# A change to a kernel

A Trainium2 kernel in Tile. Each change is traced through the code before it is run; then its result is given, and at the end why.

## The inputs

From the reference program:

~~~python
kernel_name = 'mk_conv_preact_d2_conv_nhwc128_59e05d'
~~~

The reference program's inputs, by name, type and shape:

~~~text
x: float32 [1, 256, 256, 128]
L0_conv_kv_x: float32 [1, 256, 256, 128]
L0_conv_mask_bias: float32 [1, 256, 1, 1, 256]
L0_conv_triangle_bias: float32 [1, 1, 4, 256, 256]
L0_conv_wq: float32 [4, 32, 128]
L0_conv_wk: float32 [4, 32, 128]
L0_conv_wv: float32 [4, 32, 128]
L0_conv_wg: float32 [4, 32, 128]
L0_conv_bg: float32 [4, 32]
L0_conv_wo: float32 [128, 128]
L0_conv_bo: float32 [128]
L1_conv_in_proj_w: float32 [512, 128]
L1_conv_conv_w: float32 [256, 1, 3, 3]
L1_conv_conv_b: float32 [256]
L1_conv_x_proj_w: float32 [4, 40, 256]
L1_conv_dt_proj_w: float32 [4, 256, 8]
L1_conv_dt_proj_b: float32 [4, 256]
L1_conv_A_logs: float32 [1024, 16]
L1_conv_Ds: float32 [1024]
L1_conv_norm_g: float32 [256]
L1_conv_norm_b: float32 [256]
L1_conv_out_proj_w: float32 [128, 256]
~~~

## The kernel

This version passes the check below. Parts that the changes do not touch are left out, as marked.

~~~python
from contextlib import ExitStack
import concourse.bass as bass
import concourse.tile as tile
from concourse import mybir
from concourse.masks import make_identity
from concourse._compat import with_exitstack
F32 = mybir.dt.float32
AF = mybir.ActivationFunctionType
ALU = mybir.AluOpType
AX = mybir.AxisListType
PSUM = bass.MemoryType.PSUM
DRAM = bass.MemoryType.DRAM
P = 128
N = 256
C = 128
NB = N // P
H, CH = 4, 32
RG = 4
EPS = 1e-5
D = 256
ND = D // P
ST = 16
R = 8
K = 4
LR = 4
T = LR * N
NCHK = N // LR
QT = T // 512
TB = T // P
GS = 8
def _group_norm_scale(nc, pool, psum, stats, gmat, eps, tag):
    mv = pool.tile([P, 2], F32, tag="gn_mv", name=f"mv_{tag}")
    nc.vector.bn_aggr(mv, stats)
    ps = psum.tile([P, 512], F32, tag="m", name=f"gps_{tag}")
    nc.tensor.matmul(ps[:, 0:1], gmat, mv[:, 0:1], start=True, stop=True)
# ... lines 36 to 38 left out
    nc.vector.tensor_sub(dlt[:, 0:1], mv[:, 0:1], mr[:, 0:1])
    nc.vector.tensor_mul(dlt[:, 0:1], dlt[:, 0:1], dlt[:, 0:1])
    nc.vector.tensor_add(dlt[:, 0:1], dlt[:, 0:1], mv[:, 1:2])
    ps2 = psum.tile([P, 512], F32, tag="m", name=f"gps2_{tag}")
    nc.tensor.matmul(ps2[:, 0:1], gmat, dlt[:, 0:1], start=True, stop=True)
    nc.vector.tensor_scalar(dlt[:, 1:2], ps2[:, 0:1], eps, None, ALU.add)
# ... lines 45 to 47 left out
def _normalise(nc, out, in_, mr):
    nc.vector.tensor_scalar(out, in_, mr[:, 0:1], mr[:, 1:2], ALU.subtract, ALU.mult)
def _layer0(tc, ctx, const, ident, gmat, vec, a, x1):
# ... lines 51 to 53 left out
    NG = N // RG
    BPG = RG * NB
    keep = ctx.enter_context(tc.tile_pool(name="l0keep", bufs=1))
    ld = ctx.enter_context(tc.tile_pool(name="l0ld", bufs=3))
    wk = ctx.enter_context(tc.tile_pool(name="l0wk", bufs=2))
    hp = ctx.enter_context(tc.tile_pool(name="l0head", bufs=5))
    ps_s = ctx.enter_context(tc.tile_pool(name="l0ps_s", bufs=3, space=PSUM))
    ps_m = ctx.enter_context(tc.tile_pool(name="l0ps_m", bufs=5, space=PSUM))
    def tokens(src, g):
        return src[g * RG : (g + 1) * RG].rearrange("r (b p) c -> p (r b) c", p=P)
    wT = {}
    for w in ("wq", "wk", "wv", "wg", "wo"):
        raw = ld.tile([P, C], F32, tag="wraw", name=f"raw_{w}")
        src = a[f"L0_conv_{w}"]
        nc.sync.dma_start(raw, src if w == "wo" else src.rearrange("h d c -> (h d) c"))
        pt = ps_m.tile([P, 512], F32, tag="m", name=f"pt_{w}")
        nc.tensor.transpose(pt[:, 0:P], raw, ident)
        wT[w] = keep.tile([P, P], F32, tag=w, name=f"{w}T")
        nc.scalar.copy(wT[w], pt[:, 0:P])
# ... lines 73 to 77 left out
    tri = keep.tile([P, NB, H, N], F32, tag="tri", name="tri")
    for b in range(NB):
# ... lines 80 to 83 left out
    st0 = keep.tile([P, N * N // 512, 6], F32, tag="st0", name="st0")
    for g in range(NG):
        xt = ld.tile([P, BPG, C], F32, tag="xt", name=f"xs_{g}")
        nc.sync.dma_start(xt, tokens(x, g))
        for j in range(BPG // 4):
            pt = ps_m.tile([P, 512], F32, tag="m", name=f"xsp_{g}_{j}")
            for i in range(4):
                nc.tensor.transpose(pt[:, i * P : (i + 1) * P], xt[:, 4 * j + i, :], ident)
            nc.vector.bn_stats(st0[:, g * (BPG // 4) + j, :], pt)
    mr0 = _group_norm_scale(nc, const, ps_m, st0.rearrange("p s f -> p (s f)"), gmat, EPS, "x")
    st1 = keep.tile([P, N * N // 512, 6], F32, tag="st1", name="st1")
    scale = 1.0 / float(CH) ** 0.5
    def project(g, st):
        xt = ld.tile([P, BPG, C], F32, tag="xt", name=f"xt_{g}")
        nc.sync.dma_start(xt, tokens(x, g))
        kt = ld.tile([P, BPG, C], F32, tag="kt", name=f"kt_{g}")
        nc.sync.dma_start(kt, tokens(kv, g))
        mk = ld.tile([P, RG, N], F32, tag="mk", name=f"mk_{g}")
        msrc = a["L0_conv_mask_bias"][0, g * RG : (g + 1) * RG, 0, 0, :]
        nc.sync.dma_start(mk, msrc.partition_broadcast(P))
        yield
        xn = wk.tile([P, RG * N], F32, tag="xn", name=f"xn_{g}")
        kvT = wk.tile([P, RG * N], F32, tag="kvT", name=f"kvT_{g}")
        for j in range(BPG // 4):
            cols = slice(j * 512, (j + 1) * 512)
            pt = []
            for src in (xt, kt):
                pt.append(ps_m.tile([P, 512], F32, tag="m", name=f"tp_{g}_{j}"))
                for i in range(4):
                    nc.tensor.transpose(pt[-1][:, i * P : (i + 1) * P], src[:, 4 * j + i, :], ident)
            yield
            _normalise(nc, xn[:, cols], pt[0], mr0)
            nc.scalar.copy(kvT[:, cols], pt[1])
        qT = wk.tile([P, RG * N], F32, tag="qT", name=f"qT_{g}")
        kT = wk.tile([P, RG * N], F32, tag="kT", name=f"kT_{g}")
        gT = wk.tile([P, RG * N], F32, tag="gT", name=f"gT_{g}")
        v = wk.tile([P, BPG, C], F32, tag="v", name=f"v_{g}")
        for j in range(BPG // 4):
            cols = slice(j * 512, (j + 1) * 512)
            pq = ps_m.tile([P, 512], F32, tag="m", name=f"pq_{g}_{j}")
            nc.tensor.matmul(pq, wT["wq"], xn[:, cols], start=True, stop=True)
            pk = ps_m.tile([P, 512], F32, tag="m", name=f"pk_{g}_{j}")
            nc.tensor.matmul(pk, wT["wk"], kvT[:, cols], start=True, stop=True)
            yield
            nc.vector.tensor_scalar(qT[:, cols], pq, scale, None, ALU.mult)
            nc.scalar.copy(kT[:, cols], pk)
        pend = []
        for j in range(BPG // 4):
            pv = ps_m.tile([P, 512], F32, tag="m", name=f"pv_{g}_{j}")
# ... lines 133 to 138 left out
            pend.append(pv)
        yield
        for j, pv in enumerate(pend):
            nc.scalar.copy(v[:, 4 * j : 4 * j + 4, :].rearrange("p t e -> p (t e)"), pv)
        pend = []
        for j in range(BPG // 4):
            pg = ps_m.tile([P, 512], F32, tag="m", name=f"pg_{g}_{j}")
            nc.tensor.matmul(pg, wT["wg"], xn[:, j * 512 : (j + 1) * 512], start=True, stop=True)
            pend.append(pg)
        yield
        for j, pg in enumerate(pend):
            nc.scalar.activation(gT[:, j * 512 : (j + 1) * 512], pg, AF.Sigmoid, bias=vec["bg"])
        x1t = wk.tile([P, BPG, C], F32, tag="x1t", name=f"x1t_{g}")
        st.update(xt=xt, mk=mk, qT=qT, kT=kT, gT=gT, v=v, x1t=x1t)
    def scores(g, r, h, st, row):
        if h == 0:
            row["rs"] = hp.tile([P, NB, H], F32, tag="rs", name=f"rs_{g}_{r}")
            bias = wk.tile([P, NB * H, N], F32, tag="bias", name=f"bias_{g}_{r}")
            nc.gpsimd.tensor_tensor(
                bias, tri.rearrange("p b h k -> p (b h) k"),
                st["mk"][:, r : r + 1, :].to_broadcast([P, NB * H, N]), ALU.add,
            )
            row["bias"] = bias.rearrange("p (b h) k -> p b h k", h=H)
        hs = slice(h * CH, (h + 1) * CH)
        s_ps = ps_s.tile([P, NB, N], F32, tag="s", name=f"s_{g}_{r}_{h}")
        for b in range(NB):
            nc.tensor.matmul(
                s_ps[:, b, :],
                st["qT"][hs, r * N + b * P : r * N + (b + 1) * P],
                st["kT"][hs, r * N : (r + 1) * N],
                start=True, stop=True,
            )
        s = hp.tile([P, NB, N], F32, tag="s", name=f"ss_{g}_{r}_{h}")
        nc.vector.tensor_tensor(s, s_ps, row["bias"][:, :, h, :], ALU.add)
        nm = hp.tile([P, NB], F32, tag="nm", name=f"nm_{g}_{r}_{h}")
        nc.vector.tensor_reduce(nm, s, AX.X, ALU.max, negate=True)
        for b in range(NB):
            nc.scalar.activation(
                s[:, b, :], s[:, b, :], AF.Exp, bias=nm[:, b : b + 1],
# ... lines 178 to 180 left out
    def turn(g, r, h, row):
        s = row.pop(h)
        pT = ps_s.tile([P, NB, N], F32, tag="s", name=f"pT_{g}_{r}_{h}")
        for kb in range(NB):
            for b in range(NB):
                nc.tensor.transpose(
                    pT[:, kb, b * P : (b + 1) * P], s[:, b, kb * P : (kb + 1) * P], ident
                )
        e = hp.tile([P, NB, N], F32, tag="e", name=f"e_{g}_{r}_{h}")
        if h % 2 == 0:
            nc.vector.tensor_copy(e, pT)
        else:
            nc.scalar.copy(e, pT)
        row[("e", h)] = e
    def product(g, r, h, st, row):
        if h == 0:
            row["po"] = ps_m.tile([P, NB, C], F32, tag="m", name=f"po_{g}_{r}")
        e, po = row.pop(("e", h)), row["po"]
        hs = slice(h * CH, (h + 1) * CH)
        for b in range(NB):
            for kb in range(NB):
                nc.tensor.matmul(
                    po[:, b, hs],
                    e[:, kb, b * P : (b + 1) * P],
                    st["v"][:, r * NB + kb, hs],
                    start=kb == 0, stop=kb == NB - 1,
                )
    def end_row(g, r, st, row):
        xt, gT, x1t, rs, po = st["xt"], st["gT"], st["x1t"], row["rs"], row["po"]
        nc.vector.reciprocal(rs, rs)
        o = hp.tile([P, NB, C], F32, tag="o", name=f"o_{g}_{r}")
        nc.vector.tensor_tensor(
            o.rearrange("p b (h d) -> p (b h) d", h=H),
            po.rearrange("p b (h d) -> p (b h) d", h=H),
            rs.rearrange("p b h -> p (b h)").unsqueeze(2).to_broadcast([P, NB * H, CH]),
            ALU.mult,
        )
        yield
        pot = ps_m.tile([P, N], F32, tag="m", name=f"pot_{g}_{r}")
        for b in range(NB):
            nc.tensor.transpose(pot[:, b * P : (b + 1) * P], o[:, b, :], ident)
        yield
        og = hp.tile([P, N], F32, tag="og", name=f"og_{g}_{r}")
        nc.vector.tensor_tensor(og, pot, gT[:, r * N : (r + 1) * N], ALU.mult)
        yield
        pout = ps_m.tile([P, NB, C], F32, tag="m", name=f"pout_{g}_{r}")
        for b in range(NB):
            nc.tensor.matmul(pout[:, b, :], og[:, b * P : (b + 1) * P], wT["wo"], start=True, stop=False)
            nc.tensor.matmul(pout[:, b, :], ones, bo, start=False, stop=True)
        yield
        nc.vector.tensor_tensor(
            x1t[:, r * NB : (r + 1) * NB, :], pout, xt[:, r * NB : (r + 1) * NB, :], ALU.add
        )
        if r < RG - 1:
            return
        nc.gpsimd.dma_start(tokens(x1, g), x1t)
        yield
        for j in range(BPG // 4):
            pt = ps_m.tile([P, 512], F32, tag="m", name=f"x1p_{g}_{j}")
            for i in range(4):
                nc.tensor.transpose(pt[:, i * P : (i + 1) * P], x1t[:, 4 * j + i, :], ident)
            yield
            nc.vector.bn_stats(st1[:, g * (BPG // 4) + j, :], pt)
    units = [(g, r, h) for g in range(NG) for r in range(RG) for h in range(H)]
    AHEAD = 3
    groups = [{} for _ in range(NG)]
    rows = {}
    running = {}
    def drain(gen):
        for _ in gen:
            pass
    running["project"] = project(0, groups[0])
    tails = []
    for i in range(len(units) + AHEAD):
        if i < len(units):
            g, r, h = units[i]
            if r == 0 and h == 0:
                drain(running["project"])
                running["project"] = project(g + 1, groups[g + 1]) if g + 1 < NG else iter(())
            if h == 0:
                rows[g, r] = {}
            scores(g, r, h, groups[g], rows[g, r])
        if i >= AHEAD - 1 and i - AHEAD + 1 < len(units):
            g, r, h = units[i - AHEAD + 1]
            turn(g, r, h, rows[g, r])
        if i >= AHEAD:
            g, r, h = units[i - AHEAD]
            product(g, r, h, groups[g], rows[g, r])
            if h == H - 1:
                for t in tails:
                    drain(t)
                tails = [end_row(g, r, groups[g], rows.pop((g, r)))]
        for t in (*tails, running["project"]):
            next(t, None)
    for t in tails:
        drain(t)
    return _group_norm_scale(nc, const, ps_m, st1.rearrange("p s f -> p (s f)"), gmat, EPS, "x1")
# ... lines 278 to 283 stand in the diff
    wz = const.tile([P, ND, P], F32, tag="wz", name="wz")
    xpw = const.tile([P, K, ND, R + 2 * ST], F32, tag="xpw", name="xpw")
    dtw = const.tile([R, K, ND, P], F32, tag="dtw", name="dtw")
    dD = const.tile([P, ND, P], F32, tag="dD", name="dD")
    woT = const.tile([P, ND, C], F32, tag="woT", name="woT")
    negA = const.tile([P, K * ND, ST], F32, tag="negA", name="negA")
    eps = const.tile([P, 1], F32, tag="eps", name="eps")
    nc.vector.memset(eps, EPS)
    nmr = const.tile([P, 1], F32, tag="nmr", name="nmr")
    nc.vector.tensor_scalar(nmr, mr[:, 0:1], mr[:, 1:2], -1.0, ALU.mult, ALU.mult)
    with tc.tile_pool(name="l1w", bufs=2) as wp, tc.tile_pool(name="l1wps", bufs=4, space=PSUM) as wps:
        def transposed(dst, src, rows):
            pt = wps.tile([P, 512], F32, tag="w", name="wt_ps")
            nc.tensor.transpose(pt[0 : src.shape[1], 0:rows], src, ident[0:rows, 0:rows])
            nc.scalar.copy(dst, pt[0 : src.shape[1], 0:rows])
        win = wp.tile([P, 2 * ND, C], F32, tag="win", name="win")
        nc.sync.dma_start(win, a["L1_conv_in_proj_w"].rearrange("(j p) c -> p j c", p=P))
        cw = wp.tile([P, ND, 9], F32, tag="cw", name="cw")
        nc.sync.dma_start(cw, a["L1_conv_conv_w"].rearrange("(j p) o u v -> p j (o u v)", p=P))
        for j in range(ND):
            for t in range(9):
                wt = wp.tile([P, C], F32, tag="wt", name=f"wt_{j}_{t}")
                nc.vector.tensor_scalar(wt, win[:, j, :], cw[:, j, t : t + 1], None, ALU.mult)
                transposed(wtap[:, j, t, :], wt, P)
            transposed(wz[:, j, :], win[:, ND + j, :], P)
        xraw = wp.tile([R + 2 * ST, K, D], F32, tag="xraw", name="xraw")
        nc.sync.dma_start(xraw, a["L1_conv_x_proj_w"].rearrange("k r d -> r k d"))
        draw = wp.tile([P, K * ND, R], F32, tag="draw", name="draw")
        nc.sync.dma_start(draw, a["L1_conv_dt_proj_w"].rearrange("k (j p) r -> p (k j) r", p=P))
        oraw = wp.tile([C, D], F32, tag="oraw", name="oraw")
        nc.sync.dma_start(oraw, a["L1_conv_out_proj_w"])
        for j in range(ND):
            transposed(woT[:, j, :], oraw[:, j * P : (j + 1) * P], C)
            for k in range(K):
                transposed(xpw[:, k, j, :], xraw[:, k, j * P : (j + 1) * P], R + 2 * ST)
                transposed(dtw[:, k, j, :], draw[:, k * ND + j, :], P)
        araw = wp.tile([P, K * ND, ST], F32, tag="araw", name="araw")
        nc.sync.dma_start(araw, a["L1_conv_A_logs"].rearrange("(j p) s -> p j s", p=P))
        nc.scalar.activation(araw, araw, AF.Exp)
        nc.vector.tensor_scalar(negA, araw, -1.0, None, ALU.mult)
        dsum = wp.tile([P, ND], F32, tag="dsum", name="dsum")
        nc.vector.tensor_reduce(
            dsum, vec["D"].rearrange("p (k j) -> p j k", j=ND), AX.X, ALU.add
        )
        for j in range(ND):
            nc.vector.tensor_scalar(dD[:, j, :], ident, dsum[:, j : j + 1], None, ALU.mult)
# ... lines 330 to 337 stand in the diff
    ps_m = ctx.enter_context(tc.tile_pool(name="l1ps_m", bufs=2, space=PSUM))
    def bank(name):
        return ps_m.tile([P, 512], F32, tag="m", name=name)
    def view(t, order):
        return t if order == 0 else t.rearrange("h w c -> w h c")
    def tok(t, order, r0, r1):
        return view(t, order)[r0:r1].rearrange("r (b p) c -> p r b c", p=P)
    def load_tokens(dst, src, order, r0, r1):
        for b in range(NB):
            nc.sync.dma_start(dst[:, 0 : r1 - r0, b, :], tok(src, order, r0, r1)[:, :, b, :])
    work = [(k, k % 2, c) for k in (0, 2, 1, 3) for c in range(NCHK)]
    hst = [const.tile([P, ND, ST], F32, tag=f"hst{k}", name=f"hst{k}") for k in range(K)]
    for k in range(K):
        nc.vector.memset(hst[k], 0.0)
    xn = const.tile([P, LR + 2, N + 2], F32, tag="xn", name="xn")
    nc.gpsimd.memset(xn, 0.0)
    live = {}
# ... lines 355 to 366 stand in the diff
            xt = p1.tile([P, LR + 1, NB, C], F32, tag="xt", name=f"xt1_{i}")
            load_tokens(xt, x1, o, r0, r1)
            if c == 0:
                nc.gpsimd.memset(xn[:, 0, :], 0.0)
            else:
# ... lines 372 to 379 stand in the diff
                pend = []
                for j, nr in two:
                    pt = bank(f"xtp_{i}_{j}")
                    for q in range(nr):
                        for b in range(NB):
                            nc.tensor.transpose(
                                pt[:, q * N + b * P : q * N + (b + 1) * P], xt[:, j + q, b, :],
# ... lines 387 to 400 stand in the diff
                    pc = bank(f"cv_{i}_{j}_{q}")
# ... lines 402 to 432 stand in the diff
            for j in range(ND):
                nc.tensor.matmul(
                    pq[0 : R + 2 * ST, :], xpw[:, k, j, :], xc[:, j, q * 512 : (q + 1) * 512],
# ... lines 436 to 450 stand in the diff
                pd = bank(f"dp_{i}_{j}_{q}")
                nc.tensor.matmul(
# ... lines 453 to 501 stand in the diff
            for u in range(4):
                nc.tensor.transpose(
# ... lines 504 to 516 stand in the diff
                for u in range(4):
                    nc.tensor.transpose(
# ... lines 519 to 673 stand in the diff
    const = ctx.enter_context(tc.tile_pool(name="const", bufs=1))
    dram = ctx.enter_context(tc.tile_pool(name="dram", bufs=1, space=DRAM))
    x1 = dram.tile([N, N, C], F32, tag="x1", name="x1_d")
    ident = const.tile([P, P], F32, tag="ident", name="ident")
    make_identity(nc, ident)
    gmat = const.tile([P, P], F32, tag="gmat", name="gmat")
    nc.gpsimd.memset(gmat, 0.25)
    g3 = gmat.rearrange("p (g s) -> p g s", s=4)
    nc.gpsimd.affine_select(
        out=g3, in_=g3, compare_op=ALU.is_ge, fill=0.0, base=0,
        pattern=[[-4, P // 4], [0, 4]], channel_multiplier=1,
    )
    nc.gpsimd.affine_select(
        out=g3, in_=g3, compare_op=ALU.is_ge, fill=0.0, base=3,
        pattern=[[4, P // 4], [0, 4]], channel_multiplier=-1,
    )
    rows = [
        ("bg", a["L0_conv_bg"].rearrange("h d -> (h d)").unsqueeze(0)),
        ("dt_b", a["L1_conv_dt_proj_b"].rearrange("k (j p) -> (k j) p", p=P)),
        ("D", a["L1_conv_Ds"].rearrange("(j p) -> j p", p=P)),
        ("norm_g", a["L1_conv_norm_g"].rearrange("(j p) -> j p", p=P)),
        ("norm_b", a["L1_conv_norm_b"].rearrange("(j p) -> j p", p=P)),
        ("conv_b", a["L1_conv_conv_b"].rearrange("(j p) -> j p", p=P)),
    ]
    n_rows = sum(src.shape[0] for _, src in rows)
    vecs = const.tile([P, n_rows], F32, tag="vecs", name="vecs")
    vec = {}
    with tc.tile_pool(name="vraw", bufs=1) as vp, tc.tile_pool(name="vps", bufs=1, space=PSUM) as vps:
        raw = vp.tile([n_rows, P], F32, tag="raw", name="vraw")
        at = 0
        for name, src in rows:
            n = src.shape[0]
            nc.sync.dma_start(raw[at : at + n, :], src)
            vec[name] = vecs[:, at : at + n]
            at += n
        pt = vps.tile([P, 512], F32, tag="v", name="vt_ps")
        nc.tensor.transpose(pt[:, 0:n_rows], raw, ident[0:n_rows, 0:n_rows])
        nc.scalar.copy(vecs, pt[:, 0:n_rows])
    with ExitStack() as l0:
        mr1 = _layer0(tc, l0, const, ident, gmat, vec, a, x1)
    _layer1(tc, ctx, const, dram, ident, vec, mr1, a, x1, out[0])
_INS = [
    "x", "L0_conv_kv_x", "L0_conv_mask_bias", "L0_conv_triangle_bias", "L0_conv_wq", "L0_conv_wk",
    "L0_conv_wv", "L0_conv_wg", "L0_conv_bg", "L0_conv_wo", "L0_conv_bo", "L1_conv_in_proj_w",
    "L1_conv_conv_w", "L1_conv_conv_b", "L1_conv_x_proj_w", "L1_conv_dt_proj_w",
    "L1_conv_dt_proj_b", "L1_conv_A_logs", "L1_conv_Ds", "L1_conv_norm_g", "L1_conv_norm_b",
    "L1_conv_out_proj_w",
]
def kernel(**inputs):
# ... lines 723 to 729 left out
    for name in _INS:
        v = _np.ascontiguousarray(inputs[name])
        arrays[f"in_{name}_dram"] = v
        args[name] = nc.dram_tensor(
            f"in_{name}_dram", v.shape, _mybir.dt.from_np(v.dtype), kind="ExternalInput"
        ).ap()
    out = nc.dram_tensor("out_0_dram", (1, N, N, C), F32, kind="ExternalOutput").ap()
# ... lines 737 to 740 left out
~~~

## The check

Each version is built for the chip and then run in the instruction-level simulator with its race detector on. The run must end, and the outputs must be finite and agree with the reference within bounds. A version can fail by a data race, a semaphore race, a deadlock, NaN or inf, wrong values, a read of memory that it has not written, or a refusal by the build. The simulator fills memory that was never written with NaN and refuses most reads of bytes that still belong to an earlier tile. Tile gives a tile its slot at its first write; tiles of one tag take their slots in the order in which the code first writes them, while other ready work may be reordered; a deadlock over slots is found when the kernel is built.

## Change 1, to the kernel above

~~~diff
--- before.py
+++ after.py
@@ -278,6 +278,7 @@
 def _layer1(tc, ctx, const, dram, ident, vec, mr, a, x1, out):
     nc = tc.nc
     xc_d = [dram.tile([NCHK, P, ND, T], F32, tag=f"xc{o}", name=f"xc_d{o}") for o in range(2)]
+    xcT_d = dram.tile([N, N, D], F32, tag="xcT", name="xcT_d")
     yrow_d = dram.tile([N, N, D], F32, tag="yrow", name="yrow_d")
     ycol_d = dram.tile([N, N, D], F32, tag="ycol", name="ycol_d")
     wtap = const.tile([P, ND, 9, P], F32, tag="wtap", name="wtap")
@@ -330,8 +331,8 @@
     p1 = ctx.enter_context(tc.tile_pool(name="l1p1", bufs=1))
     p2 = ctx.enter_context(tc.tile_pool(name="l1p2", bufs=2))
     p3 = ctx.enter_context(tc.tile_pool(name="l1p3", bufs=3))
-    p4 = ctx.enter_context(tc.tile_pool(name="l1p4", bufs=4))
     ring = ctx.enter_context(tc.tile_pool(name="l1ring", bufs=GS))
+    scaled = ctx.enter_context(tc.tile_pool(name="l1sc", bufs=5))
     bcd = ctx.enter_context(tc.tile_pool(name="l1bcd", bufs=3, space=DRAM))
     ps_s = ctx.enter_context(tc.tile_pool(name="l1ps_s", bufs=2, space=PSUM))
     ps_y = ctx.enter_context(tc.tile_pool(name="l1ps_y", bufs=1, space=PSUM))
@@ -355,12 +356,23 @@
     def chunk(i):
         k, o, c = work[i]
         return k, o, (c if k < 2 else NCHK - 1 - c)
+    SU = ND * ST
+    total = SU * len(work)
+    def token_rows(dst, r0):
+        return dst[r0 : r0 + LR].rearrange("r (b p) d -> p (r b) d", p=P)
     def prep(i):
         k, o, cc = chunk(i)
-        fwd = k < 2
         w = {}
         live[i] = w
-        if fwd:
+        def new_xc():
+            w["xc"] = p1.tile([P, ND, T], F32, tag="xc", name=f"xc_{i}")
+            return w["xc"]
+        def turned(dst, src, name):
+            pt = bank(name)
+            for u in range(4):
+                nc.tensor.transpose(pt[:, u * P : (u + 1) * P], src(u), ident)
+            return lambda: nc.scalar.copy(dst, pt.rearrange("p (u c) -> p u c", c=P) if len(dst.shape) == 3 else pt)
+        if k == 0:
             c = cc
             r0 = 0 if c == 0 else c * LR + 1
             r1 = N if c == NCHK - 1 else (c + 1) * LR + 1
@@ -372,8 +384,7 @@
                 nc.gpsimd.tensor_copy(xn[:, 0:2, :], xn[:, LR : LR + 2, :])
             if c == NCHK - 1:
                 nc.gpsimd.memset(xn[:, LR + 1, :], 0.0)
-            yield
-            yield
+            yield (-8, False)
             base = r0 - (c * LR - 1)
             groups = [(j, min(2, r1 - r0 - j)) for j in range(0, r1 - r0, 2)]
             for two in (groups[0:2], groups[2:]):
@@ -387,14 +398,13 @@
                                 ident,
                             )
                     pend.append((base + j, nr, pt))
-                yield
+                yield (-7, False)
                 for r, nr, pt in pend:
                     nc.scalar.activation(
                         xn[:, r : r + nr, 1 : N + 1],
                         pt[:, 0 : nr * N].rearrange("p (r n) -> p r n", n=N),
                         AF.Identity, bias=nmr, scale=mr[:, 1:2],
                     )
-            xc = None
             for j in range(ND):
                 pend = []
                 for q in range(QT):
@@ -402,31 +412,64 @@
                     for t in range(9):
                         u, v = divmod(t, 3)
                         nc.tensor.matmul(
-                            pc,
-                            wtap[:, j, t if o == 0 else 3 * v + u, :],
-                            xn[:, 2 * q + u : 2 * q + u + 2, v : v + N],
+                            pc, wtap[:, j, t, :], xn[:, 2 * q + u : 2 * q + u + 2, v : v + N],
                             start=t == 0, stop=t == 8,
                         )
-                        if t % 3 == 2:
-                            yield
+                        if t % 3 == 2 and (q, t) != (QT - 1, 8):
+                            yield (-6, False)
                     pend.append((q, pc))
-                if xc is None:
-                    xc = p1.tile([P, ND, T], F32, tag="xc", name=f"xc_{i}")
+                yield (0, True)
+                xc = w["xc"] if j else new_xc()
                 for q, pc in pend:
                     nc.scalar.activation(
                         xc[:, j, q * 512 : (q + 1) * 512], pc, AF.Silu,
                         bias=vec["conv_b"][:, j : j + 1],
                     )
-            yield
             nc.sync.dma_start(xc_d[o][cc], xc)
+            yield (10, False)
+        elif k == 1:
+            yield (0, False)
+            xc = new_xc()
+            for hh in range(2):
+                xs = p1.tile([P, 2, NB, D], F32, tag="xt", name=f"xs_{i}_{hh}")
+                load_tokens(xs, xcT_d, 1, cc * LR + 2 * hh, cc * LR + 2 * hh + 2)
+                yield (3 + 4 * hh, False)
+                pend = [
+                    turned(
+                        xc[:, j, hh * 512 : (hh + 1) * 512],
+                        lambda u: xs[:, u // NB, u % NB, j * P : (j + 1) * P],
+                        f"xsp_{i}_{hh}_{j}",
+                    )
+                    for j in range(ND)
+                ]
+                yield (4 + 4 * hh, False)
+                for f in pend:
+                    f()
+            nc.sync.dma_start(xc_d[o][cc], xc)
+            yield (10, False)
         else:
-            for _ in range(10):
-                yield
-            xc = p1.tile([P, ND, T], F32, tag="xc", name=f"xc_{i}")
+            yield (12 if k == 2 else 6, False)
+            xc = new_xc()
             nc.sync.dma_start(xc, xc_d[o][cc])
-            for _ in range(7):
-                yield
-        w["xc"] = xc
+            yield (14, False)
+            if k == 2:
+                for hh in range(2):
+                    xs = p1.tile([P, 2 * NB, D], F32, tag="xt", name=f"xs_{i}_{hh}")
+                    pend = [
+                        turned(
+                            xs[:, :, j * P : (j + 1) * P],
+                            lambda u: xc[:, j, (4 * hh + u) * P : (4 * hh + u + 1) * P],
+                            f"xsp_{i}_{hh}_{j}",
+                        )
+                        for j in range(ND)
+                    ]
+                    yield (15, False)
+                    for f in pend:
+                        f()
+                    r0 = cc * LR + 2 * hh
+                    nc.sync.dma_start(
+                        xcT_d[r0 : r0 + 2].rearrange("r (b p) d -> p (r b) d", p=P), xs
+                    )
         px = []
         for q in range(QT):
             pq = bank(f"xp_{i}_{q}")
@@ -436,15 +479,14 @@
                     start=j == 0, stop=j == ND - 1,
                 )
             px.append(pq)
-        yield
+        yield (11, False)
         xd = p1.tile([R + 2 * ST, T], F32, tag="xd", name=f"xd_{i}")
         for q in range(QT):
             nc.scalar.copy(xd[:, q * 512 : (q + 1) * 512], px[q][0 : R + 2 * ST, :])
         bc = bcd.tile([2 * ST, T], F32, tag="bc", name=f"bc_{i}")
         nc.sync.dma_start(bc, xd[R : R + 2 * ST, :])
-        w["bc"] = bc.rearrange("(two n) t -> n two t", two=2)
-        dt = p2.tile([P, ND, T], F32, tag="dt", name=f"dt_{i}")
-        w["dt"] = dt
+        w["b"], w["c"] = bc[0:ST], bc[ST : 2 * ST]
+        w["dt"], w["dtu"] = [None] * ND, [None] * ND
         for j in range(ND):
             pend = []
             for q in range(QT):
@@ -453,49 +495,58 @@
                     pd, dtw[:, k, j, :], xd[0:R, q * 512 : (q + 1) * 512], start=True, stop=True
                 )
                 pend.append((q, pd))
-            yield
+            yield (12 if j == 0 else 20, True)
+            pool = p2 if j == 0 else p1
+            dt = pool.tile([P, T], F32, tag=f"dt{j}", name=f"dt_{i}_{j}")
+            w["dt"][j] = dt
             for q, pd in pend:
-                cols = slice(q * 512, (q + 1) * 512)
-                b = vec["dt_b"][:, k * ND + j : k * ND + j + 1]
-                nc.scalar.activation(dt[:, j, cols], pd, AF.Softplus, bias=b)
-        yield
-        dtu = p2.tile([P, ND, T], F32, tag="dtu", name=f"dtu_{i}")
-        nc.gpsimd.tensor_tensor(dtu, dt, xc, ALU.mult)
-        w["dtu"] = dtu
-    def load_bc(i, n):
-        t = ring.tile([P, 2, T], F32, tag="bc", name=f"b_{i}_{n}")
-        nc.sync.dma_start(t, live[i]["bc"][n].partition_broadcast(P))
-        live[i]["b", n] = t
+                nc.scalar.activation(
+                    dt[:, q * 512 : (q + 1) * 512], pd, AF.Softplus,
+                    bias=vec["dt_b"][:, k * ND + j : k * ND + j + 1],
+                )
+            yield (0, False)
+            dtu = pool.tile([P, T], F32, tag=f"dtu{j}", name=f"dtu_{i}_{j}")
+            w["dtu"][j] = dtu
+            nc.gpsimd.tensor_tensor(dtu, dt, xc[:, j, :], ALU.mult)
+            if j == 0:
+                yield (20, False)
+                pt = bank(f"btp_{i}")
+                for t in range(TB):
+                    nc.tensor.transpose(
+                        pt[:, t * (R + ST) : (t + 1) * (R + ST)],
+                        xd[0 : R + ST, t * P : (t + 1) * P], ident[0 : R + ST, 0 : R + ST],
+                    )
+                w["bT"] = p1.tile([P, TB, R + ST], F32, tag="bT", name=f"bT_{i}")
+                nc.scalar.copy(
+                    w["bT"].rearrange("p t n -> p (t n)"), pt[:, 0 : TB * (R + ST)]
+                )
+                w["dtuT"] = p1.tile([P, TB, D], F32, tag="dtuT", name=f"dtuT_{i}")
+            yield (21 if j == 0 else 23, False)
+            pend = [
+                turned(
+                    w["dtuT"][:, 4 * q : 4 * q + 4, j * P : (j + 1) * P],
+                    lambda u: dtu[:, (4 * q + u) * P : (4 * q + u + 1) * P],
+                    f"dtp_{i}_{j}_{q}",
+                )
+                for q in range(QT)
+            ]
+            if j == 0:
+                for f in pend:
+                    f()
+            else:
+                yield (24, False)
+                for f in pend:
+                    f()
     def finish(i):
         k, o, cc = chunk(i)
-        ys = live[i]["ys"]
         r0 = cc * LR
         if k != 3:
-            dst = yrow_d if k != 1 else ycol_d
-            nc.sync.dma_start(
-                dst[r0 : r0 + LR].rearrange("r (b p) d -> p (r b) d", p=P), ys
-            )
-            yield
+            yield (3, False)
+            nc.sync.dma_start(token_rows(yrow_d if k != 1 else ycol_d, r0), live[i]["ys"])
             return
         xt = p1.tile([P, LR + 1, NB, C], F32, tag="xt", name=f"xt3_{i}")
         load_tokens(xt, x1, 1, r0, r0 + LR)
-        yield
-        bs = p1.tile([P, TB, 6], F32, tag="bs", name=f"bs_{i}")
-        mv = p1.tile([P, TB, 2], F32, tag="mv", name=f"mv_{i}")
-        for t in range(TB):
-            nc.vector.bn_stats(bs[:, t, :], ys[:, t, :])
-            nc.vector.bn_aggr(mv[:, t, :], bs[:, t, :])
-            if t % 2 == 1:
-                yield
-        rstd = p1.tile([P, TB, 1], F32, tag="rstd", name=f"rstd_{i}")
-        nc.scalar.activation(rstd, mv[:, :, 1:2], AF.Ln, bias=eps)
-        nc.scalar.activation(rstd, rstd, AF.Exp, scale=-0.5)
-        yield
-        for t in range(TB):
-            nc.gpsimd.tensor_scalar(
-                ys[:, t, :], ys[:, t, :], mv[:, t, 0:1], rstd[:, t, :], ALU.subtract, ALU.mult
-            )
-        xf = xn.rearrange("p r n -> p (r n)")
+        yield (2, False)
         pend = []
         for g in range(2):
             pt = bank(f"x3p_{i}_{g}")
@@ -504,13 +555,45 @@
                     pt[:, u * P : (u + 1) * P], xt[:, 2 * g + u // NB, u % NB, :], ident
                 )
             pend.append(pt)
-        yield
+        yield (3, False)
+        xf = xn.rearrange("p r n -> p (r n)")
         for g, pt in enumerate(pend):
             nc.scalar.activation(
                 xf[:, g * 512 : (g + 1) * 512], pt, AF.Identity, bias=nmr, scale=mr[:, 1:2]
             )
-        yg = p1.tile([P, ND, T], F32, tag="yg", name=f"yg_{i}")
-        for j in range(ND):
+        ys = live[i]["ys"]
+        bs = p1.tile([P, TB, 6], F32, tag="bs", name=f"bs_{i}")
+        mv = p1.tile([P, TB, 2], F32, tag="mv", name=f"mv_{i}")
+        for t in range(TB):
+            nc.vector.bn_stats(bs[:, t, :], ys[:, t, :])
+            nc.vector.bn_aggr(mv[:, t, :], bs[:, t, :])
+            if t == TB // 2 - 1:
+                yield (4, False)
+        yield (5, True)
+        rstd = p1.tile([P, TB, 1], F32, tag="rstd", name=f"rstd_{i}")
+        nc.scalar.activation(rstd, mv[:, :, 1:2], AF.Ln, bias=eps)
+        nc.scalar.activation(rstd, rstd, AF.Exp, scale=-0.5)
+        yield (6, False)
+        mrs = p1.tile([P, TB, 1], F32, tag="mrs", name=f"mrs_{i}")
+        nc.vector.scalar_tensor_tensor(mrs, mv[:, :, 0:1], -1.0, rstd, ALU.mult, ALU.mult)
+        def gate(j):
+            pend = []
+            for q in range(QT):
+                pz = bank(f"z_{i}_{j}_{q}")
+                nc.tensor.matmul(
+                    pz, wz[:, j, :], xf[:, q * 512 : (q + 1) * 512], start=True, stop=True
+                )
+                pend.append((q, pz))
+            return pend
+        def opened(pend):
+            sz = p1.tile([P, T], F32, tag="sz", name=f"sz_{i}")
+            for q, pz in pend:
+                nc.scalar.activation(sz[:, q * 512 : (q + 1) * 512], pz, AF.Silu)
+            return sz
+        yg = wtap.rearrange("p j t c -> p (j t c)")[:, 0 : ND * T].rearrange(
+            "p (j t) -> p j t", j=ND
+        )
+        def normed(j):
             pend = []
             for q in range(QT):
                 pt = bank(f"yt_{i}_{j}_{q}")
@@ -519,155 +602,271 @@
                         pt[:, u * P : (u + 1) * P], ys[:, 4 * q + u, j * P : (j + 1) * P], ident
                     )
                 pend.append((q, pt))
-            yield
+            return pend
+        def scaled_shifted(j, pend):
             for q, pt in pend:
                 nc.scalar.activation(
                     yg[:, j, q * 512 : (q + 1) * 512], pt, AF.Identity,
                     bias=vec["norm_b"][:, j : j + 1], scale=vec["norm_g"][:, j : j + 1],
                 )
-        sz = p1.tile([P, ND, T], F32, tag="sz", name=f"sz_{i}")
-        for j in range(ND):
-            pend = []
-            for q in range(QT):
-                pz = bank(f"z_{i}_{j}_{q}")
-                nc.tensor.matmul(
-                    pz, wz[:, j, :], xf[:, q * 512 : (q + 1) * 512], start=True, stop=True
-                )
-                pend.append((q, pz))
-            yield
-            for q, pz in pend:
-                nc.scalar.activation(sz[:, j, q * 512 : (q + 1) * 512], pz, AF.Silu)
-        yield
-        nc.gpsimd.tensor_tensor(sz, sz, yg, ALU.mult)
-        yield
-        yield
+        z = gate(0)
+        yield (7, False)
+        for t in range(TB):
+            nc.scalar.activation(
+                ys[:, t, :], ys[:, t, :], AF.Identity, bias=mrs[:, t, :], scale=rstd[:, t, :]
+            )
+            if t == TB // 2 - 1:
+                yield (8, False)
+        yield (9, True)
+        sz = opened(z)
+        yg0 = normed(0)
+        yield (10, False)
+        scaled_shifted(0, yg0)
+        yield (11, False)
+        nc.gpsimd.tensor_tensor(yg[:, 0, :], yg[:, 0, :], sz, ALU.mult)
+        z = gate(1)
+        yield (12, True)
+        sz = opened(z)
+        yg1 = normed(1)
+        yield (14, False)
+        scaled_shifted(1, yg1)
+        yield (15, False)
+        nc.gpsimd.tensor_tensor(yg[:, 1, :], yg[:, 1, :], sz, ALU.mult)
+        yield (18, False)
+        pend = []
         for g in range(2):
             po = bank(f"out_{i}_{g}")
             for u in range(4):
                 t = 4 * g + u
                 for j in range(ND):
                     nc.tensor.matmul(
-                        po[:, u * P : (u + 1) * P], sz[:, j, t * P : (t + 1) * P], woT[:, j, :],
+                        po[:, u * P : (u + 1) * P], yg[:, j, t * P : (t + 1) * P], woT[:, j, :],
                         start=j == 0, stop=j == ND - 1,
                     )
-            yield
+            pend.append(po)
+        yield (20, False)
+        for g, po in enumerate(pend):
             rows = xt[:, 2 * g : 2 * g + 2, :, :].rearrange("p r b c -> p (r b c)")
             nc.vector.tensor_tensor(rows, rows, po, ALU.add)
-        yield
+        yield (22, False)
         for b in range(NB):
             nc.sync.dma_start(tok(out, 1, r0, r0 + LR)[:, :, b, :], xt[:, 0:LR, b, :])
     passes = ((0, 0), (0, 1), (1, 1), (1, 0))
-    steps = [(p, g, j, g * GS + m, m) for p, (g, j) in enumerate(passes) for m in range(GS)]
-    units = [(i, *s) for i in range(len(work)) for s in steps]
-    slot, inp = {}, {}
+    def at(u):
+        i, s = divmod(u, SU)
+        p, m = divmod(s, GS)
+        g, j = passes[p]
+        return i, p, g, j, g * GS + m, m
+    slot, decays, inp, states, prod, bt, ct, sc = {}, {}, {}, {}, {}, {}, {}, {}
+    bring = p3
+    def load_b(u):
+        i, p, g, j, n, m = at(u)
+        bt[u] = bring.tile([P, T], F32, tag="b", name=f"b_{u}")
+        nc.sync.dma_start(bt[u], live[i]["b"][n].partition_broadcast(P))
+    def load_c(i, n):
+        ct[i, n] = ring.tile([P, T], F32, tag="c", name=f"c_{i}_{n}")
+        nc.sync.dma_start(ct[i, n], live[i]["c"][n].partition_broadcast(P))
+    def new_slot(u):
+        slot[u] = ps_s.tile([P, T], F32, tag="s", name=f"s_{u}")
+        return slot[u]
     def decay(u):
-        i, p, g, j, n, m = units[u]
-        k = work[i][0]
-        slot[u] = ps_s.tile([P, T], F32, tag="s", name=f"dA_{i}_{n}_{j}")
+        i, p, g, j, n, m = at(u)
+        if u % 4 < 2:
+            decays[u] = new_slot(u)
+        else:
+            decays[u] = p2.tile([P, T], F32, tag="dA", name=f"dA_{u}")
         nc.scalar.activation(
-            slot[u], live[i]["dt"][:, j, :], AF.Exp, scale=negA[:, k * ND + j, n : n + 1]
+            decays[u], live[i]["dt"][j], AF.Exp,
+            scale=negA[:, work[i][0] * ND + j, n : n + 1],
         )
     def feed(u):
-        i, p, g, j, n, m = units[u]
-        inp[u] = p4.tile([P, T], F32, tag="bu", name=f"bu_{i}_{n}_{j}")
-        nc.gpsimd.tensor_tensor(
-            inp[u], live[i]["dtu"][:, j, :], live[i]["b", n][:, 0, :], ALU.mult
+        i, p, g, j, n, m = at(u)
+        inp[u] = p2.tile([P, T], F32, tag="bu", name=f"bu_{u}")
+        nc.gpsimd.tensor_tensor(inp[u], live[i]["dtu"][j], bt.pop(u), ALU.mult)
+    def scale_block(i, n, t):
+        if t == 0:
+            sc[i, n] = scaled.tile([P, TB, D], F32, tag="sc", name=f"sc_{i}_{n}")
+        nc.scalar.mul(
+            sc[i, n][:, t, :], live[i]["dtuT"][:, t, :], live[i]["bT"][:, t, R + n : R + n + 1]
         )
-    def add_tokens(y, src, j, start):
+    def feed_turned(u):
+        i, p, g, j, n, m = at(u)
+        inp[u] = new_slot(u)
+        for t in range(TB):
+            nc.tensor.transpose(
+                inp[u][:, t * P : (t + 1) * P], sc[i, n][:, t, j * P : (j + 1) * P], ident
+            )
+    def add_tokens(y, src, start):
         for q in range(QT):
             nc.tensor.matmul(
-                y[:, 4 * q : 4 * q + 4, :], ident, src[:, 4 * q : 4 * q + 4, j * P : (j + 1) * P],
+                y[:, 4 * q : 4 * q + 4, :], ident, src[:, 4 * q : 4 * q + 4, :],
                 start=start, stop=False,
             )
-    def unit(u, late, sides):
-        i, p, g, j, n, m = units[u]
+    def load_sum(i, j):
         k, o, cc = chunk(i)
-        fwd = k < 2
+        r0 = cc * LR
+        live[i]["yl"] = p1.tile([P, TB, P], F32, tag="yl", name=f"yl_{i}_{j}")
+        yl = live[i]["yl"].rearrange("p (r b) d -> p r b d", b=NB)
+        src = (ycol_d if k == 3 else yrow_d)[:, :, j * P : (j + 1) * P]
+        load_tokens(yl, src, 1 if k == 1 else 0, r0, r0 + LR)
+    late = []
+    def add_up(u):
+        i, p, g, j, n, m = at(u)
+        k = work[i][0]
         w = live[i]
-        if u + 1 < len(units):
-            decay(u + 1)
-        if u + 3 < len(units):
-            feed(u + 3)
-        while late:
-            late.pop()()
-        for s in sides:
-            next(s, None)
-        if m == 0 and p != 2:
-            w["y"] = ps_y.tile([P, TB, P], F32, tag="y", name=f"y_{i}_{p}")
-            if p == 3:
-                add_tokens(w["y"], w["part"], 0, True)
-            elif k == 0:
-                for t in range(TB):
-                    nc.tensor.matmul(
-                        w["y"][:, t, :], w["xc"][:, j, t * P : (t + 1) * P], dD[:, j, :],
-                        start=t % 4 == 0, stop=False,
-                    )
-        y = w["y"]
-        if m == 0 and p >= 2 and k != 0:
-            add_tokens(y, w["yl"], j, False)
-        first = m == 0 and p < 2 and k != 0
+        first = False
+        if m == 0:
+            if p != 2:
+                w["y"] = ps_y.tile([P, TB, P], F32, tag="y", name=f"y_{i}_{p}")
+                if p == 3:
+                    add_tokens(w["y"], w["part"], True)
+                elif k == 2:
+                    for t in range(TB):
+                        nc.tensor.matmul(
+                            w["y"][:, t, :], w["xc"][:, j, t * P : (t + 1) * P], dD[:, j, :],
+                            start=t % 4 == 0, stop=False,
+                        )
+                else:
+                    first = True
+            if p >= 2 and k != 0:
+                add_tokens(w["y"], w["yl"], False)
         last = m == GS - 1 and p != 1
-        a, b = slot.pop(u), inp.pop(u)
-        onpool = m % 4 == 1
-        h = b if onpool else a
-        eng = nc.gpsimd if onpool else nc.vector
-        rev = (lambda x: x) if fwd else (lambda x: x[:, ::-1])
-        nc.vector.tensor_tensor_scan(
-            rev(h), rev(a), rev(b), hst[k][:, j, n : n + 1], ALU.mult, ALU.add
-        )
-        end = T - 1 if fwd else 0
-        hc = p3.tile([P, T], F32, tag="hc", name=f"hc_{i}_{n}_{j}")
-        eng.tensor_tensor(hc, h, w["b", n][:, 1, :], ALU.mult)
-        nc.scalar.copy(hst[k][:, j, n : n + 1], h[:, end : end + 1])
+        hc = prod.pop(u)
         for t in range(TB):
             nc.tensor.matmul(
-                y[:, t, :], hc[:, t * P : (t + 1) * P], ident, is_transpose=True,
+                w["y"][:, t, :], hc[:, t * P : (t + 1) * P], ident, is_transpose=True,
                 start=first and t % 4 == 0, stop=last and t % 4 == 3,
             )
-        if p == 1:
-            load_bc(i, GS + m)
-        if p == 3 and i + 1 < len(work):
-            load_bc(i + 1, m)
-        if p == 0 and m == GS - 1 and k != 0:
-            w["yl"] = p1.tile([P, TB, D], F32, tag="yl", name=f"yl_{i}")
-            r0 = cc * LR
-            yl = w["yl"].rearrange("p (r b) d -> p r b d", b=NB)
-            if k == 1:
-                load_tokens(yl, yrow_d, 1, r0, r0 + LR)
-            else:
-                load_tokens(yl, yrow_d if k == 2 else ycol_d, 0, r0, r0 + LR)
         if last:
             def leave():
                 if p == 0:
                     w["part"] = p1.tile([P, TB, P], F32, tag="part", name=f"part_{i}")
-                    nc.scalar.copy(w["part"], y)
+                    nc.scalar.copy(w["part"], w["y"])
                     return
                 if p == 2:
                     w["ys"] = p1.tile([P, TB, D], F32, tag="ys", name=f"ys_{i}")
-                nc.scalar.copy(w["ys"][:, :, j * P : (j + 1) * P], y)
+                nc.scalar.copy(w["ys"][:, :, j * P : (j + 1) * P], w["y"])
             late.append(leave)
-    def drain(s):
-        for _ in s:
+    def scan(u):
+        i, p, g, j, n, m = at(u)
+        k = work[i][0]
+        rev = (lambda x: x) if k < 2 else (lambda x: x[:, ::-1])
+        a, b = decays.pop(u), inp.pop(u)
+        nc.vector.tensor_tensor_scan(
+            rev(b), rev(a), rev(b), hst[k][:, j, n : n + 1], ALU.mult, ALU.add
+        )
+        states[u] = b
+    def times_c(u):
+        i, p, g, j, n, m = at(u)
+        prod[u] = p3.tile([P, T], F32, tag="hc", name=f"hc_{u}")
+        eng = nc.gpsimd if u % 4 < 2 else nc.vector
+        eng.tensor_tensor(prod[u], states[u], ct[i, n], ALU.mult)
+    def carry(u):
+        i, p, g, j, n, m = at(u)
+        k = work[i][0]
+        end = T - 1 if k < 2 else 0
+        nc.scalar.copy(hst[k][:, j, n : n + 1], states.pop(u)[:, end : end + 1])
+    queue = []
+    def plan(i):
+        for g in range(2):
+            for b, m in enumerate((2, 3, 6, 7)):
+                if g == 0:
+                    s = SU * (i - 1) + (25, 26, 27, 30)[b]
+                else:
+                    s = SU * i + (0, 10, 11, 14)[b]
+                for t in range(TB):
+                    queue.append((s, i, g * GS + m, t))
+    RATE = (2, 3, 2, 4)
+    sides = []
+    class Side:
+        def __init__(self, gen, base):
+            self.gen, self.base, self.on = gen, base, (-99, False)
+    def run_sides(u):
+        taken = False
+        for d in list(sides):
+            s, table = d.on
+            if u - d.base < s or (table and (u % 4 != 1 or taken)):
+                continue
+            taken = taken or table
+            d.on = next(d.gen, None)
+            if d.on is None:
+                sides.remove(d)
+        return taken
+    def run_scaling(u, most):
+        while queue and most and queue[0][0] <= u:
+            scale_block(*queue.pop(0)[1:])
+            most -= 1
+    def step(u):
+        i, s = divmod(u, SU)
+        q = u % 4
+        ok = lambda v: 0 <= v < total
+        if ok(u + 8) and q < 2:
+            load_b(u + 8)
+        if ok(u - 3):
+            vi, p, g, j, n, m = at(u - 3)
+            if p == 1:
+                load_c(vi, GS + m)
+            elif p == 3 and vi + 1 < len(work):
+                load_c(vi + 1, m)
+        if ok(u) and work[i][0] != 0:
+            if s == 9:
+                load_sum(i, 1)
+            elif s == 20:
+                load_sum(i, 0)
+        if ok(u - 1):
+            carry(u - 1)
+        if ok(u + 1) and q in (3, 0):
+            decay(u + 1)
+        if ok(u + 3) and q in (3, 0):
+            decay(u + 3)
+        if ok(u + 3) and q in (1, 2):
+            feed(u + 3)
+        if ok(u + 1) and q in (1, 2):
+            feed_turned(u + 1)
+        if q == 2:
+            while late:
+                late.pop(0)()
+        if s == 0:
+            if ok(u):
+                plan(i + 1) if i + 1 < len(work) else None
+            if 0 < i <= len(work):
+                sides.append(Side(finish(i - 1), SU * i))
+            if i + 1 < len(work) and work[i + 1][0] != 0:
+                sides.append(Side(prep(i + 1), SU * i))
+        if s == SU - 10 and i + 2 < len(work) and work[i + 2][0] == 0:
+            sides.append(Side(prep(i + 2), SU * (i + 1)))
+        taken = run_sides(u)
+        if ok(u):
+            run_scaling(u, 1 if taken else RATE[s // GS])
+        for v in {0: (u - 3, u - 2), 1: (u - 2,), 2: (u - 2,), 3: ()}[q]:
+            if ok(v):
+                add_up(v)
+        if ok(u):
+            scan(u)
+            times_c(u)
+    def whole(gen):
+        for _ in gen:
             pass
     with tc.manual_schedule():
-        drain(prep(0))
+        whole(prep(0))
+        plan(0)
+        for u in (0, 1, 4, 5):
+            load_b(u)
         for m in range(GS):
-            load_bc(0, m)
+            load_c(0, m)
+        sides.append(Side(prep(1), 0))
+        for u in range(-10, 0):
+            run_sides(u)
+        run_scaling(0, 3 * TB)
         decay(0)
-        for u in range(3):
-            feed(u)
-        late = []
-        for i in range(len(work)):
-            done = finish(i - 1) if i > 0 else iter(())
-            ahead = prep(i + 1) if i + 1 < len(work) else iter(())
-            for s in range(len(steps)):
-                if s == len(steps) - GS:
-                    drain(ahead)
-                unit(i * len(steps) + s, late, [done, ahead])
-            drain(done)
-            live.pop(i - 2, None)
-        late.pop()()
-        drain(finish(len(work) - 1))
+        decay(2)
+        feed(0)
+        feed(1)
+        for u in range(total + SU):
+            step(u)
+            if u >= total + 4 and not sides:
+                break
+        assert not (sides or queue or late or prod or states)
 @with_exitstack
 def kernel_body(ctx: ExitStack, tc: tile.TileContext, a, out):
     nc = tc.nc
~~~

### Trace

**Step 1. Hunks in order.**
- DRAM: adds `xcT_d`.
- Pools: drops `p4`, adds `scaled` (5 bufs).
- `prep`: yields become `(step, table)` pairs. Column pass k=1 reads `xcT_d`; k=2 writes it. `dt`/`dtu` split per j: j=0 in `p2`, j=1 in `p1`. New single-buffer `bT` and `dtuT`.
- `finish`: re-timed; `yg` aliases `wtap`; new `mrs`.
- Units: tag `b` lives in `p3` (3 bufs), `c` in `ring` (8), `dA` and `bu` in `p2` (2), `hc` in `p3`. PSUM `s` (2 slots) holds either the decay or the transposed input.
- Driver: `step(u)`, `sides`, `queue`, `RATE`, all under `tc.manual_schedule()`.

**Step 2. PSUM space.** `ps_s` is 2 × 4096 B = 4 banks, `ps_y` is 2 and `ps_m` is 2, so 8 banks per partition: exactly the count the Trainium skill's PSUM page gives.

**Step 3. SBUF space, in bytes.**
- const, small tiles rounded to 32 B: `ident`, `gmat` 1024; `vecs` 96; group-norm scraps about 128 (partly left out); `wtap` 9216; `wz` 1024; `xpw` 1280; `dtw` 4096; `dD` 1024; `woT` 1024; `negA` 512; `eps`, `nmr` 64; `hst` 512; `xn` 6208. Sum 26208.
- `p1`: `xc` 8192, `xt` 5120, `xd` 4096, `dt1` and `dtu1` 8192, `bT` 768, `dtuT` 8192, the small ones 320, `sz` 4096, `yl` 4096, `part` 4096, `ys` 8192. Sum 55360.
- `p2`: 4 tags × 2 × 4096 = 32768. `p3`: 2 × 3 × 4096 = 24576. `ring`: 32768. `scaled`: 5 × 8192 = 40960.

The total is 212640 against about 208 KiB. It fits, though with only about 200 bytes left, and a fourth `b` buffer would not.

**Step 4. PSUM slots `s`.** Each unit v takes one slot at step v-1: a decay if v%4 < 2, else `feed_turned`. For v=2 the last reader is `carry(2)` at the head of step 3, and `decay(4)` follows it in step 3. Two slots suffice in code order.

**Step 5. Operands.** For u%4 < 2 the scan has decay in PSUM and `b` in SBUF. For u%4 >= 2 decay is `dA` in SBUF and input in PSUM. Each has one PSUM tensor input. `times_c` uses gpsimd only when `states` is SBUF `bu`. Legal.

**Step 6. `bu`, `dA`, `hc`, `c`.** `feed(4)` at step 1 follows `carry(0)`. `decay(6)` at step 3 follows `scan(2)`. `hc` peaks at units 1, 2, 3 in step 3: three tiles, three slots. `load_c(vi, GS + m)` runs three steps after the last `times_c` of the old tile. All close in code order.

**Step 7. Tag `b`.** `bring = p3`, so three slots. The start runs `for u in (0, 1, 4, 5): load_b(u)`. Unit 0, 1 and 4 fill the pool. The DMA into `bt[5]` needs the slot of `bt[0]`, whose only reader, `feed(0)`, stands further down, after `run_sides` and `run_scaling`. Is this a one-off at the start? At step 1, `load_b(9)` heads the step while units 4, 5 and 8 are live, and `feed(4)` comes later in that step. Again four are wanted. If the manual order is kept whole, the first write waits on work placed behind it. Reader and writer sit on different engines, however (sync and gpsimd), so a scheduler that kept only per-engine order might still escape. How far `manual_schedule` fixes cross-engine order is not printed, so a place without that escape is worth seeking.

**Step 8. `bT`, one buffer in `p1`.** `scale_block(i, n, t)` reads `live[i]["bT"]` on scalar; `prep(i+1)` overwrites that slot with `nc.scalar.copy` at its `(20, False)` resume. Are all scalings of chunk i issued before then? Take i in the k=3 run with `finish(i-1)` also k=3.

`finish` resumes at steps 0, 2, 3, 4, 5(table), 6, 7, 8, 9(table), 10, 11, then `yield (12, True)` waits for u%4==1: step 13, so `taken` is true at 13.

`prep(i+1)`, k=3, resumes at 0, 6, 14, 15, then `(12, True)` is met at step 17, `taken` again. Step 18 makes `dtu`, then `yield (20, False)`; step 20 makes `bT`.

**Step 9. The queue in that chunk.** The later second-group entries open at s = 10 (n=11), 11 (n=14), 14 (n=15), eight blocks each. `RATE` is 3 in steps 8–15 and 2 in 16–23, and 1 when taken.
- 10: n=11 t0–2. 11: t3–5. 12: t6, t7, n=14 t0. 13 (taken): t1. 14: t2–4. 15: t5–7.
- 16: n=15 t0, t1. 17 (taken): t2. 18: t3, t4. 19: t5, t6. 20: t7.

Within step 20, `run_sides(u)` precedes `run_scaling`. So the copy into `bT` of chunk i+1 is issued before `scale_block(i, 15, 7)` reads the old `bT`. The new copy waits for the slot, and the slot waits for a later instruction on the same engine. Both stand on ScalarE under `tc.manual_schedule()`, so this order cannot clear itself. With only the table turn at 17, as in the k=3 run when `finish(i-1)` is not k=3, 25 places exist for 24 blocks by step 19, which does fit.

**Step 10. Remaining places.**
- `dt1`: last decay for s=23 is at step 20; the new `dt1` comes at 21 or later. Closes.
- `scaled`: n=11 at step 10 follows `feed_turned` of n=2 at step 9. Closes.
- `yg` over `wtap`: conv reads belong to k=0 only, and `finish` for k=3 runs after all of them. `ND * T` = 2048 of 2304 columns fits.
- `xcT_d`: all k=2 preps precede the k=1 preps, so its rows are written before they are read.
- `xt`: the k=3 finish shares the tag with k=0, 1, 2 preps, which have ended by then.

**Step 11. Weighing.** No value fault or illegal operand was found, and space fits narrowly. Two slot cycles stand. The first met is tag `b`: four loads into three slots before the first reader in the code. The `bT` cycle in the last pass lies on one engine and is the firmer. Both would be found at the build. The forecast is a deadlock over slots; the main doubt is how freely the builder reorders under `manual_schedule`.

Verdict before the run: it deadlocks (chance of passing: 14 in 100).

### Result

The version deadlocked.

~~~text
DeadlockException: Deadlock detected!
Tile xc_128_145357 (needed by I-145440, InstTensorCopy from kernel.py::374) is waiting for a slot of tag 'xc' of pool 'l1p1' (bufs=1); all of that tag's slots are held by xc_127_144730.
Tile bu_4072_145469 (needed by I-145470, InstTensorTensor from kernel.py::685) is waiting for a slot of tag 'bu' of pool 'l1p2' (bufs=2); all of that tag's slots are held by bu_4068_145346, bu_4069_145377.
Tile b_4077_145466 (needed by I-145467, InstDMACopy from kernel.py::665) is waiting for a slot of tag 'b' of pool 'l1p3' (bufs=3); all of that tag's slots are held by b_4072_145311, b_4073_145341, b_4076_145433.
Tile xsp_128_1_0_145523 (needed by I-145524, InstMatmult from kernel.py::373) is waiting for a slot of tag 'm' of pool 'l1ps_m' (bufs=2); all of that tag's slots are held by xsp_128_0_0_145417, xsp_128_0_1_145422.
If the tiles on a line above must be live at the same time, raise bufs= for their tag or give some of them another tag.
  line 936, in kernel: with _tile.TileContext(nc) as tc:
~~~

## Trying a fix

Tile `xc_128`, for the first k=1 chunk, wants the single slot of `xc_127`. Changed `prep(128)` resumes at steps 0, 1, 3, 4; step 4's scalar copies write `xc_128`. But `add_up` of unit 8 in chunk 127, k=2, reads `xc_127` for `dD` only at step 10, and the scalar queue must first deliver later decays. Copies that come at step 11 or later follow that read.

Two neighbouring timing slips need mending: `dtuT`'s j=1 half is written at step 28 (its table turn misses 21), yet scaling starts at 25; and `bT` is replaced before the last scaling. So `bT` moves to 19, k=2 reaches its first table turn by 17, `RATE` drains the queue by 18, and `finish` frees its banks at 19. Retiming needs no SBUF.

~~~diff
--- before.py
+++ after.py
@@ -434,5 +434,5 @@
                 xs = p1.tile([P, 2, NB, D], F32, tag="xt", name=f"xs_{i}_{hh}")
                 load_tokens(xs, xcT_d, 1, cc * LR + 2 * hh, cc * LR + 2 * hh + 2)
-                yield (3 + 4 * hh, False)
+                yield (10 + 2 * hh, False)
                 pend = [
                     turned(
@@ -443,5 +443,5 @@
                     for j in range(ND)
                 ]
-                yield (4 + 4 * hh, False)
+                yield (11 + 2 * hh, False)
                 for f in pend:
                     f()
@@ -449,8 +449,8 @@
             yield (10, False)
         else:
-            yield (12 if k == 2 else 6, False)
+            yield (11 if k == 2 else 6, False)
             xc = new_xc()
             nc.sync.dma_start(xc, xc_d[o][cc])
-            yield (14, False)
+            yield (13 if k == 2 else 14, False)
             if k == 2:
                 for hh in range(2):
@@ -464,5 +464,5 @@
                         for j in range(ND)
                     ]
-                    yield (15, False)
+                    yield (14, False)
                     for f in pend:
                         f()
@@ -510,5 +510,5 @@
             nc.gpsimd.tensor_tensor(dtu, dt, xc[:, j, :], ALU.mult)
             if j == 0:
-                yield (20, False)
+                yield (19, False)
                 pt = bank(f"btp_{i}")
                 for t in range(TB):
@@ -522,5 +522,5 @@
                 )
                 w["dtuT"] = p1.tile([P, TB, D], F32, tag="dtuT", name=f"dtuT_{i}")
-            yield (21 if j == 0 else 23, False)
+            yield (20 if j == 0 else 23, False)
             pend = [
                 turned(
@@ -645,5 +645,5 @@
                     )
             pend.append(po)
-        yield (20, False)
+        yield (19, False)
         for g, po in enumerate(pend):
             rows = xt[:, 2 * g : 2 * g + 2, :, :].rearrange("p r b c -> p (r b c)")
@@ -777,5 +777,5 @@
                 for t in range(TB):
                     queue.append((s, i, g * GS + m, t))
-    RATE = (2, 3, 2, 4)
+    RATE = (2, 3, 4, 4)
     sides = []
     class Side:
~~~

The k=1 copies come at steps 11 and 13, after the last read of `xc_127`. With table turns at 13 and 17, the 24 late scalings end at step 18: 9, 1, 6, 4, 1, then 3 blocks. `bT` follows at 19, `dt1` at 21 and the whole `dtuT` at 24. No tile grows. The main risks are the two `m` banks, the four-into-three loads of tag `b`, and a value fault that the deadlock hid. Chance of passing: 70 in 100.

The patched version passed the check.

The pass confirms that the retiming cures the `xc` cycle for the check; the patched version was not run on a chip. The four loads into the three `b` slots still stand and build. No run tested the `dtuT`, `bT`, `RATE` or `finish` edits alone. The patch delays the preparation of every k=1 chunk, though only chunk 128 follows k=2.

## Why change 1 failed

With one buffer, a new tile's first write waits for the last read of the old one. Here the copies into `xc_128` stand on ScalarE in step 4, and the last read of `xc_127`, in step 10, needs ScalarE work placed behind them. One such piece is `carry(4068)` in step 5, which must free a `bu` slot for the waiting `bu_4072`. Before the change only k=0 chunks read `xc` for `dD`, and the k=2 preparation that followed passed ten yields before it wrote `xc`. The change moved those reads to k=2 and replaced k=1's convolution, with its yields, by an early turn.

On a chip. The build stops while the instructions are being ordered, so no program exists and nothing reaches a chip.

The trace in hindsight. The outcome was reached by a wrong cause: no step tested `xc` between chunks 127 and 128, and step 10 omitted it. Step 11 is false: "The first met is tag `b`". Its "Two slot cycles stand" is false of tag `b` as well: the patched version keeps those loads and three slots, and passes. Step 7's own doubt, that a scheduler "might still escape", is settled for them.

Steps 8 and 9 recount correctly: in the k=3 run the last old-`bT` scaling falls in step 20, behind the new copy. The failing build did not reach that place, so no run showed it. In the patched version those scalings end at step 18 and the copy comes at 19.

The trace also missed that scaling opens at step 25, while the j=1 half of `dtuT` is written only at step 28. The patched version writes it at 24.

To carry over. When preparation of the next chunk is moved earlier over a single-buffer tag, find the last reader of the old tile for each kind of pass, and check the boundary where one kind follows another.
